# A change to a kernel

A Trainium2 kernel in raw Bass. Each change is traced through the code before it is run; then its result is given, and at the end why.

## The reference

~~~python
import numpy as np
import jax
import jax.numpy as jnp
def _softmax(x, axis=-1):
    return jax.nn.softmax(x, axis=axis)
def _gelu(x):
    return jax.nn.gelu(x, approximate=True)
def _silu(x):
    return jax.nn.silu(x)
def _sigmoid(x):
    return jax.nn.sigmoid(x)
def _layernorm(x, axis=-1, eps=1e-05):
    m = jnp.mean(x, axis=axis, keepdims=True)
    v = jnp.var(x, axis=axis, keepdims=True)
    return (x - m) / jnp.sqrt(v + eps)
def _scatter_add(tgt, idx, src, axis=0):
    return tgt.at[idx].add(src)
def _segment_sum(src, seg, n):
    return jax.ops.segment_sum(src, seg, n)
kernel_name = 'mk_rec_standalone_d1_rec_r8_76b491'
def setup_inputs(seed: int=0):
    np.random.seed(seed)
    _w = jnp.asarray
    def _rec_inputs():
        import jax
        import jax.numpy as jnp
        _rk = jax.random.key(seed)
        r_x = -9.80646e-05 + 1.00041 * jax.random.normal(jax.random.fold_in(_rk, 1), (512, 256), jnp.float32)
        return r_x
    r_x = _rec_inputs()
    def _L0_rec_setup():
        import jax, jax.numpy as jnp
        import numpy as np
        N_FEATURES = 256
        K_DIM = 16
        BATCH = 256
        key = jax.random.key(seed)
        k1, k2, k3 = jax.random.split(key, 3)
        x = jax.random.normal(k1, (BATCH, N_FEATURES), dtype=jnp.float32)
        w = jax.random.normal(k2, (N_FEATURES,), dtype=jnp.float32)
        v = jax.random.normal(k3, (N_FEATURES, K_DIM), dtype=jnp.float32)
        return {'x': x, 'w': w, 'v': v}
    _L0_rec_all = _L0_rec_setup()
    _L0_rec_in = {k: v for k, v in _L0_rec_all.items() if k in ('w', 'v')}
    del _L0_rec_all
    return {'r_x': r_x, 'L0_rec_w': _L0_rec_in['w'], 'L0_rec_v': _L0_rec_in['v']}
def reference(r_x, L0_rec_w, L0_rec_v):
    import jax
    import jax.numpy as jnp
    def _L0_rec_ref(x, w, v):
        import jax, jax.numpy as jnp
        import numpy as np
        N_FEATURES = 256
        K_DIM = 16
        BATCH = 256
        linear = w * x
        vv = v @ v.T
        inter = jnp.einsum('bi,bj,ij->bij', x, x, vv)
        B = x.shape[0]
        return jnp.concatenate([linear, inter.reshape(B, -1)], axis=1)
    y = _L0_rec_ref(r_x, L0_rec_w, L0_rec_v)
    return y
_drawn_inputs = setup_inputs
def setup_inputs(seed=0):
    import zlib
    import numpy as np
    out = dict(_drawn_inputs(seed))
    spreads = {}
    factors = {'L0_rec_w': 3.971}
    for name, (base, spread) in spreads.items():
        noise = np.random.default_rng([zlib.crc32(name.encode()), seed]).standard_normal(out[name].shape)
        drawn = base * np.exp(spread * noise) if base else spread * noise
        out[name] = jnp.asarray(drawn.astype(out[name].dtype))
    for name, factor in factors.items():
        out[name] = (out[name] * factor).astype(out[name].dtype)
    return out
~~~

## The kernel

This version passes the check below.

~~~python
import concourse.bass as bass
from concourse import mybir
from contextlib import ExitStack
def pairwise_interactions(nc: bass.Bass, x: bass.AP, w: bass.AP, v: bass.AP, out: bass.AP):
    fp32 = mybir.dt.float32
    ALU = mybir.AluOpType
    ACT = mybir.ActivationFunctionType
    P = 128
    B, F = x.shape
    K = v.shape[1]
    H = F // P
    CHUNK = 32
    CHUNKS = B // CHUNK
    ROWS = B // P
    BANKS = 8
    DMA = 16
    SLOTS = 8
    PAD = 32
    FOUR = P // PAD
    HEADS = 16
    HEAD_STEPS = FOUR + 1
    HEAD_EACH = FOUR // 2
    PER_HEAD = CHUNK // FOUR
    HEAD_BATCHES = HEADS * FOUR
    TURN_AT = 5
    LINEAR_AT = 12
    TILE = 64
    TILES = P // TILE
    BLOCK = TILE // K
    GROUP = BLOCK * TILES
    GROUPS = (B - HEAD_BATCHES) // GROUP
    RUN = 8
    RUNS = F // RUN
    PER_CHUNK = CHUNK // GROUP
    LOOP = SLOTS
    LOOPS = GROUPS // LOOP
    OUTS = 8
    MID = OUTS // 2
    STEPS = OUTS + 1
    BY_ACT = (0, 3, 4, 6, 7)
    BY_DVE = (1, 2, 5)
    MADE = HEADS * FOUR
    MOVED = HEADS * HEAD_EACH
    linear_out = out[:, 0:F]
    inter_out = out[:, F:F + F * F]
    ctx = ExitStack()
    with ctx:
        def sb(name, shape, dt=fp32):
            return ctx.enter_context(nc.sbuf_tensor(name, shape, dt))
        def sem(name):
            return ctx.enter_context(nc.semaphore(name))
        x_sb = sb("x_sb", [CHUNK, CHUNKS * F])
        x_rows = sb("x_rows", [P, ROWS, F])
        w_rows = sb("w_rows", [P, F])
        linear = sb("linear", [P, ROWS, F])
        ident = sb("ident", [P, P])
        v_sb = sb("v_sb", [P, H, K])
        head_pick = sb("head_pick", [CHUNK, PER_HEAD, P])
        head_v = sb("head_v", [P, H, FOUR, PAD])
        head_vT = sb("head_vT", [P, F])
        sides = [sb(f"sides{n}", [P, F]) for n in range(2)]
        pick = sb("pick", [CHUNK, PER_CHUNK, P])
        block_mask = sb("block_mask", [P, BLOCK])
        v_wide = sb("v_wide", [P, H, GROUP, K])
        vT = sb("vT", [P, F])
        vT_blocks = sb("vT_blocks", [P, F, BLOCK])
        moving = [sb(f"moving{n}", [P, F]) for n in range(2)]
        fixed = [sb(f"fixed{n}", [P, RUN, RUNS, BLOCK]) for n in range(2)]
        inter = sb("inter", [P, SLOTS, TILES, RUN * F])
        bank = [ctx.enter_context(nc.psum_tensor(f"bank{n}", [P, H, F], fp32)) for n in range(BANKS)]
        def head_bank(n, pos):
            return bank[(HEAD_STEPS * n + pos) % BANKS]
        HEAD_TURNED = head_bank(-1, FOUR)
        TURNED = head_bank(TURN_AT + 1, 2)
        def head_out(n):
            return inter[:, n // TILES, n % TILES, :].rearrange("p (e f) -> p e f", e=FOUR)
        def place(o):
            return o if o < MID else o + 1
        def bank_at(i, pos):
            return bank[(STEPS * i + pos) % BANKS]
        v_zeroed = sem("v_zeroed")
        v_repeated = sem("v_repeated")
        v_loaded = sem("v_loaded")
        w_loaded = sem("w_loaded")
        x_first_loaded = sem("x_first_loaded")
        x_loaded = sem("x_loaded")
        x_rows_loaded = sem("x_rows_loaded")
        ident_zeroed = sem("ident_zeroed")
        ident_ready = sem("ident_ready")
        picks_zeroed = sem("picks_zeroed")
        head_pick_ready = sem("head_pick_ready")
        pick_ready = sem("pick_ready")
        mask_step = sem("mask_step")
        mask_ready = sem("mask_ready")
        head_turned = sem("head_turned")
        head_vT_ready = sem("head_vT_ready")
        v_wide_ready = sem("v_wide_ready")
        turned = sem("turned")
        vT_ready = sem("vT_ready")
        blocks_ready = sem("blocks_ready")
        head_spread = sem("head_spread")
        head_sides_ready = sem("head_sides_ready")
        spread = sem("spread")
        sides_ready = sem("sides_ready")
        made = sem("made")
        act_moved = sem("act_moved")
        dve_moved = sem("dve_moved")
        stored = [sem(f"stored{j}") for j in range(SLOTS)]
        early_stored = sem("early_stored")
        linear_made = sem("linear_made")
        linear_stored = sem("linear_stored")
        block = ctx.enter_context(nc.Block())
        @block.sync
        def _(sp):
            sp.dma_start(v_sb[:, :, :], v.rearrange("(h p) k -> p h k", p=P)).then_inc(v_loaded, DMA)
            sp.dma_start(x_sb[:, F:].rearrange("p (c f) -> p c f", f=F),
                         x[CHUNK:B, :].rearrange("(c p) f -> p c f", p=CHUNK)).then_inc(x_loaded, DMA)
            sp.dma_start(x_rows[:, :, :], x.rearrange("(p c) f -> p c f", c=ROWS)).then_inc(x_rows_loaded, DMA)
            def store_head(n, e0, e1, done):
                rows = inter_out[n * FOUR + e0:n * FOUR + e1, :]
                sp.dma_start(rows.rearrange("b (p f) -> p b f", p=P), head_out(n)[:, e0:e1, :]).then_inc(done, DMA)
            sp.wait_ge(act_moved, 1)
            store_head(0, 0, 1, early_stored)
            sp.wait_ge(dve_moved, 1)
            store_head(0, 1, 2, early_stored)
            sp.wait_ge(act_moved, 2)
            store_head(0, 2, 3, early_stored)
            sp.wait_ge(dve_moved, 2)
            store_head(0, 3, 4, stored[0])
            sp.wait_ge(act_moved, 3)
            sp.wait_ge(dve_moved, 3)
            store_head(1, 0, 2, early_stored)
            sp.wait_ge(act_moved, 4)
            sp.wait_ge(dve_moved, 4)
            store_head(1, 2, 4, stored[0])
            for n in range(2, HEADS):
                sp.wait_ge(act_moved, (n + 1) * HEAD_EACH)
                sp.wait_ge(dve_moved, (n + 1) * HEAD_EACH)
                store_head(n, 0, FOUR, stored[n // TILES])
                if n == LINEAR_AT:
                    sp.wait_ge(linear_made, 1)
                    sp.dma_start(linear_out.rearrange("(p c) f -> p c f", c=ROWS), linear[:, :, :]).then_inc(linear_stored, DMA)
            for m in range(GROUPS):
                for h in range(TILES):
                    sp.wait_ge(act_moved, MOVED + m * len(BY_ACT) + (4, 5)[h])
                    sp.wait_ge(dve_moved, MOVED + m * len(BY_DVE) + (2, 3)[h])
                    b = HEAD_BATCHES + m * GROUP + h * BLOCK
                    sp.dma_start(inter_out[b:b + BLOCK, :].rearrange("b (q f) -> q b f", q=RUNS),
                                 inter[:, m % SLOTS, h, :]).then_inc(stored[m % SLOTS], DMA)
            sp.wait_ge(linear_stored, DMA)
            sp.wait_ge(early_stored, 4 * DMA)
            for i in range(SLOTS):
                sp.wait_ge(stored[i], TILES * DMA * (LOOPS + 1))
        @block.gpsimd
        def _(pool):
            pool.memset(ident[:, :], 0.0).then_inc(ident_zeroed, 1)
            pool.wait_ge(ident_zeroed, 1)
            pool.affine_select(out=ident[:, :], in_=ident[:, :], compare_op=ALU.not_equal, fill=1.0,
                               base=0, pattern=[[-1, P]], channel_multiplier=1).then_inc(ident_ready, 1)
            pool.wait_ge(picks_zeroed, 1)
            for g0, g1 in ((0, 2), (2, PER_HEAD)):
                columns = head_pick[:, g0:g1, :].rearrange("p g (e k) -> p (g e) k", k=PAD)
                pool.affine_select(out=columns, in_=columns, compare_op=ALU.not_equal, fill=1.0, base=-FOUR * g0,
                                   pattern=[[-1, (g1 - g0) * FOUR], [0, PAD]],
                                   channel_multiplier=1).then_inc(head_pick_ready, 1)
            pool.wait_ge(v_loaded, DMA)
            pool.tensor_copy(v_wide[:, :, :, :], v_sb[:, :, :].rearrange("p h (a k) -> p h a k", a=1)
                             .to_broadcast([P, H, GROUP, K])).then_inc(v_wide_ready, 1)
            pool.wait_ge(picks_zeroed, 2)
            columns = pick[:, :, :].rearrange("p g (e k) -> p (g e) k", k=K)
            pool.affine_select(out=columns, in_=columns, compare_op=ALU.not_equal, fill=1.0,
                               base=0, pattern=[[-1, CHUNK], [0, K]],
                               channel_multiplier=1).then_inc(pick_ready, 1)
            pool.wait_ge(picks_zeroed, 3)
            for h in range(TILES):
                rows = block_mask[h * TILE:(h + 1) * TILE, :]
                pool.affine_select(out=rows, in_=rows, compare_op=ALU.is_ge, fill=0.0, base=0,
                                   pattern=[[-K, BLOCK]], channel_multiplier=1).then_inc(mask_step, 1)
                pool.wait_ge(mask_step, h + 1)
                pool.affine_select(out=rows, in_=rows, compare_op=ALU.is_ge, fill=0.0, base=K - 1,
                                   pattern=[[K, BLOCK]], channel_multiplier=-1).then_inc(mask_ready, 1)
            pool.wait_ge(mask_ready, TILES)
            pool.wait_ge(w_loaded, DMA)
            pool.wait_ge(x_rows_loaded, DMA)
            pool.tensor_tensor(linear[:, :, :], x_rows[:, :, :],
                               w_rows[:, :].rearrange("p (a f) -> p a f", a=1).to_broadcast([P, ROWS, F]),
                               ALU.mult).then_inc(linear_made, 1)
            pool.wait_ge(vT_ready, 1)
            pool.tensor_tensor(vT_blocks[:, :, :],
                               vT[:, :].rearrange("p (f a) -> p f a", a=1).to_broadcast([P, F, BLOCK]),
                               block_mask[:, :].rearrange("p (a c) -> p a c", a=1).to_broadcast([P, F, BLOCK]),
                               ALU.mult).then_inc(blocks_ready, 1)
        @block.tensor
        def _(pe):
            def spread_head(n, to):
                c = n // PER_HEAD
                pe.matmul(to, head_pick[:, n % PER_HEAD, :], x_sb[:, c * F:(c + 1) * F],
                          start=True, stop=True).then_inc(head_spread, 1)
            def head_group(n):
                if n >= 2:
                    pe.wait_ge(dve_moved, (n - 2) * HEAD_EACH + 1)
                if n < HEADS - 1:
                    if n == 1:
                        pe.wait_ge(head_pick_ready, 2)
                    if n == PER_HEAD - 1:
                        pe.wait_ge(x_loaded, DMA)
                    spread_head(n + 1, head_bank(n, 0)[:, 0, :])
                else:
                    pe.wait_ge(pick_ready, 1)
                    pe.matmul(head_bank(n, 0)[:, 0, :], pick[:, 0, :],
                              x_sb[:, HEAD_BATCHES // CHUNK * F:(HEAD_BATCHES // CHUNK + 1) * F],
                              start=True, stop=True).then_inc(spread, 1)
                pe.wait_ge(head_sides_ready, n + 1)
                for t in range(H):
                    for e in range(FOUR):
                        if t == 0:
                            if e == 0 and n >= 2:
                                pe.wait_ge(act_moved, (n - 1) * HEAD_EACH)
                            if e == 1 and n >= 2:
                                pe.wait_ge(dve_moved, (n - 1) * HEAD_EACH)
                            if e == 1 and n == TURN_AT + 1:
                                pe.wait_ge(vT_ready, 1)
                            if e == 3 and n >= 1:
                                pe.wait_ge(act_moved, n * HEAD_EACH - 1)
                        rows = slice(e * PAD, e * PAD + K)
                        mm = pe.matmul(head_bank(n, 1 + e)[:, t, :], sides[n % 2][rows, t::H], sides[n % 2][rows, :],
                                       start=True, stop=True)
                        if t == H - 1:
                            mm.then_inc(made, 1)
            def wait_bank(r, i, pos, first=False):
                before = STEPS * i + pos - BANKS
                if first and before < 0:
                    n, at = HEADS + before // HEAD_STEPS, before % HEAD_STEPS
                    if at == 0:
                        pe.wait_ge(sides_ready, 1)
                    elif at % 2 == 1:
                        pe.wait_ge(act_moved, n * HEAD_EACH + (at + 1) // 2)
                    else:
                        pe.wait_ge(dve_moved, n * HEAD_EACH + at // 2)
                    return
                m, at = r * LOOP + before // STEPS, before % STEPS
                if at == MID:
                    pe.wait_ge(sides_ready, m + 2)
                else:
                    o = at if at < MID else at - 1
                    if o in BY_ACT:
                        pe.wait_ge(act_moved, MOVED + m * len(BY_ACT) + BY_ACT.index(o) + 1)
                    else:
                        pe.wait_ge(dve_moved, MOVED + m * len(BY_DVE) + BY_DVE.index(o) + 1)
            def spread_next(r, i):
                g = (i + 1) % PER_CHUNK
                c = HEAD_BATCHES // CHUNK + r * (LOOP // PER_CHUNK) + (i + 1) // PER_CHUNK
                pe.matmul(bank_at(i, MID)[:, 0, :], pick[:, g, :], x_sb[:, bass.ds(c * F, F)],
                          start=True, stop=True).then_inc(spread, 1)
            def make_outputs(r, i, two, first, spread_waits=False):
                for t in (0, 1):
                    for h in range(TILES):
                        pos = place(TILES * two + h)
                        if spread_waits and t == 1 and h == TILES - 1:
                            wait_bank(r, i, MID, first)
                        if t == 0:
                            wait_bank(r, i, pos, first)
                        rows = slice(h * TILE, (h + 1) * TILE)
                        mm = pe.matmul(bank_at(i, pos)[:, t, :],
                                       fixed[i % 2][rows, 2 * two + t, :, :].rearrange("p q c -> p (q c)"),
                                       moving[i % 2][rows, :], start=True, stop=True)
                        if t == 1:
                            mm.then_inc(made, 1)
            def make_group(r, i, first, last):
                pe.wait_ge(sides_ready, r * LOOP + i + 1)
                more = not (last and i == LOOP - 1)
                make_outputs(r, i, 0, first)
                make_outputs(r, i, 1, first, more)
                if more:
                    spread_next(r, i)
                make_outputs(r, i, 2, first)
                make_outputs(r, i, 3, first)
            pe.wait_ge(ident_ready, 1)
            pe.wait_ge(v_repeated, 1)
            for h in range(H):
                tr = pe.transpose(HEAD_TURNED[:, 0, h * P:(h + 1) * P],
                                  head_v[:, h, :, :].rearrange("p e k -> p (e k)"), ident[:, :])
            tr.then_inc(head_turned, 1)
            pe.wait_ge(head_pick_ready, 1)
            pe.wait_ge(x_first_loaded, DMA)
            spread_head(0, head_bank(-1, 0)[:, 0, :])
            for n in range(HEADS):
                head_group(n)
                if n == TURN_AT:
                    pe.wait_ge(v_wide_ready, 1)
                    pe.wait_ge(dve_moved, TURN_AT * HEAD_EACH)
                    for h in range(H):
                        tr = pe.transpose(TURNED[:, 0, h * P:(h + 1) * P],
                                          v_wide[:, h, :, :].rearrange("p e k -> p (e k)"), ident[:, :])
                    tr.then_inc(turned, 1)
            for i in range(LOOP):
                make_group(0, i, True, False)
            with pe.Fori(1, LOOPS - 1) as r:
                for i in range(LOOP):
                    make_group(r, i, False, False)
            for i in range(LOOP):
                make_group(LOOPS - 1, i, False, True)
        @block.scalar
        def _(act):
            act.dma_start(x_sb[:, 0:F], x[0:CHUNK, :]).then_inc(x_first_loaded, DMA)
            act.dma_start(w_rows[:, :], w.rearrange("(a f) -> a f", a=1).to_broadcast([P, F])).then_inc(w_loaded, DMA)
            for n in range(HEADS):
                for e in (0, 2):
                    act.wait_ge(made, n * FOUR + (e + 1))
                    act.activation(head_out(n)[:, e, :], head_bank(n, 1 + e)[:, :, :].rearrange("p t f -> p (t f)"),
                                   ACT.Copy).then_inc(act_moved, 1)
                if n == TURN_AT:
                    act.wait_ge(turned, 1)
                    act.activation(vT[:, :], TURNED[:, 0, :], ACT.Copy).then_inc(vT_ready, 1)
            act.wait_ge(early_stored, 4 * DMA)
            def move_group(r, i):
                act.wait_ge(stored[i], (r + 1) * (TILES * DMA))
                for o in BY_ACT:
                    act.wait_ge(made, MADE + (r * LOOP + i) * OUTS + (o + 1))
                    h, two = o % TILES, o // TILES
                    act.activation(inter[:, i, h, two * 2 * F:(two + 1) * 2 * F],
                                   bank_at(i, place(o))[:, :, :].rearrange("p t f -> p (t f)"),
                                   ACT.Copy).then_inc(act_moved, 1)
            with act.Fori(0, LOOPS) as r:
                for i in range(LOOP):
                    move_group(r, i)
        @block.vector
        def _(dve):
            dve.memset(head_v[:, :, :, :], 0.0).then_inc(v_zeroed, 1)
            dve.memset(head_pick[:, :, :], 0.0).then_inc(picks_zeroed, 1)
            dve.memset(pick[:, :, :], 0.0).then_inc(picks_zeroed, 1)
            dve.memset(block_mask[:, :], 1.0).then_inc(picks_zeroed, 1)
            dve.wait_ge(v_zeroed, 1)
            dve.wait_ge(v_loaded, DMA)
            dve.tensor_copy(head_v[:, :, :, 0:K], v_sb[:, :, :].rearrange("p h (a k) -> p h a k", a=1)
                            .to_broadcast([P, H, FOUR, K])).then_inc(v_repeated, 1)
            dve.wait_ge(head_turned, 1)
            dve.tensor_copy(head_vT[:, :], HEAD_TURNED[:, 0, :]).then_inc(head_vT_ready, 1)
            dve.wait_ge(head_vT_ready, 1)
            dve.wait_ge(head_spread, 1)
            dve.tensor_tensor(sides[0][:, :], head_bank(-1, 0)[:, 0, :], head_vT[:, :], ALU.mult).then_inc(head_sides_ready, 1)
            def make_sides(spread_x, n):
                dve.tensor_tensor(moving[n][:, :], spread_x, vT[:, :], ALU.mult)
                dve.tensor_tensor(fixed[n][:, :, :, :].rearrange("p t q c -> p q t c"),
                                  spread_x.rearrange("p (q t a) -> p q t a", t=RUN, a=1).to_broadcast([P, RUNS, RUN, BLOCK]),
                                  vT_blocks[:, :, :].rearrange("p (q t) c -> p q t c", t=RUN),
                                  ALU.mult).then_inc(sides_ready, 1)
            for n in range(HEADS):
                if n >= 1:
                    dve.wait_ge(made, n * FOUR)
                if n < HEADS - 1:
                    dve.wait_ge(head_spread, n + 2)
                    dve.tensor_tensor(sides[(n + 1) % 2][:, :], head_bank(n, 0)[:, 0, :], head_vT[:, :],
                                      ALU.mult).then_inc(head_sides_ready, 1)
                else:
                    dve.wait_ge(vT_ready, 1)
                    dve.wait_ge(blocks_ready, 1)
                    dve.wait_ge(spread, 1)
                    make_sides(head_bank(n, 0)[:, 0, :], 0)
                for e in (1, 3):
                    dve.wait_ge(made, n * FOUR + (e + 1))
                    dve.tensor_copy(head_out(n)[:, e, :],
                                    head_bank(n, 1 + e)[:, :, :].rearrange("p t f -> p (t f)")).then_inc(dve_moved, 1)
            dve.wait_ge(early_stored, 4 * DMA)
            def move_group(r, i, last):
                m = r * LOOP + i
                dve.wait_ge(stored[i], (r + 1) * (TILES * DMA))
                for o in BY_DVE:
                    if o == 5 and not (last and i == LOOP - 1):
                        dve.wait_ge(spread, m + 2)
                        dve.wait_ge(made, MADE + m * OUTS)
                        make_sides(bank_at(i, MID)[:, 0, :], (i + 1) % 2)
                    dve.wait_ge(made, MADE + m * OUTS + (o + 1))
                    h, two = o % TILES, o // TILES
                    dve.tensor_copy(inter[:, i, h, two * 2 * F:(two + 1) * 2 * F],
                                    bank_at(i, place(o))[:, :, :].rearrange("p t f -> p (t f)")).then_inc(dve_moved, 1)
            with dve.Fori(0, LOOPS - 1) as r:
                for i in range(LOOP):
                    move_group(r, i, False)
            for i in range(LOOP):
                move_group(LOOPS - 1, i, True)
_INS = ['r_x', 'L0_rec_w', 'L0_rec_v']
def kernel(**inputs):
    import numpy as _np
    import concourse.bacc as _bacc
    from concourse import mybir as _mybir
    from concourse.bass_utils import run_bass_kernel_spmd as _run
    nc = _bacc.Bacc("TRN2", target_bir_lowering=False, num_devices=1)
    arrays, args = {}, []
    for name in _INS:
        a = _np.ascontiguousarray(inputs[name])
        arrays[f"in_{name}_dram"] = a
        args.append(nc.dram_tensor(f"in_{name}_dram", a.shape, _mybir.dt.from_np(a.dtype), kind="ExternalInput").ap())
    b, f = inputs['r_x'].shape
    args.append(nc.dram_tensor("out_0_dram", (b, f + f * f), _mybir.dt.float32, kind="ExternalOutput").ap())
    pairwise_interactions(nc, *args)
    r = _run(nc, [arrays], core_ids=[0])
    return r.results[0]["out_0_dram"]
~~~

## The check

Each version is built for the chip and then run in the instruction-level simulator with its race detector on. The run must end, and the outputs must be finite and agree with the reference within bounds. A version can fail by a data race, a semaphore race, a deadlock, NaN or inf, wrong values, a read of memory that it has not written, or a refusal by the build. The simulator fills memory that was never written with NaN and refuses most reads of bytes that still belong to an earlier tile.

## Change 1, to the kernel above

~~~diff
--- before.py
+++ after.py
@@ -22,6 +22,8 @@
     HEAD_EACH = FOUR // 2
     PER_HEAD = CHUNK // FOUR
     HEAD_BATCHES = HEADS * FOUR
+    PAIRS = FOUR // 2
+    HALVED = 1
     TURN_AT = 5
     LINEAR_AT = 12
     TILE = 64
@@ -40,7 +42,8 @@
     BY_ACT = (0, 3, 4, 6, 7)
     BY_DVE = (1, 2, 5)
     MADE = HEADS * FOUR
-    MOVED = HEADS * HEAD_EACH
+    MOVED = HALVED + HEADS * HEAD_EACH
+    WARMING = 5
     linear_out = out[:, 0:F]
     inter_out = out[:, F:F + F * F]
     ctx = ExitStack()
@@ -58,6 +61,9 @@
         head_pick = sb("head_pick", [CHUNK, PER_HEAD, P])
         head_v = sb("head_v", [P, H, FOUR, PAD])
         head_vT = sb("head_vT", [P, F])
+        zeros = sb("zeros", [P, P])
+        x_pair = sb("x_pair", [P, PAIRS, F])
+        pair_sides = sb("pair_sides", [P, PAIRS, F])
         sides = [sb(f"sides{n}", [P, F]) for n in range(2)]
         pick = sb("pick", [CHUNK, PER_CHUNK, P])
         block_mask = sb("block_mask", [P, BLOCK])
@@ -68,25 +74,37 @@
         fixed = [sb(f"fixed{n}", [P, RUN, RUNS, BLOCK]) for n in range(2)]
         inter = sb("inter", [P, SLOTS, TILES, RUN * F])
         bank = [ctx.enter_context(nc.psum_tensor(f"bank{n}", [P, H, F], fp32)) for n in range(BANKS)]
+        FIRST_SPREAD, FIRST_HALVES, FIRST_WHOLE, HEAD_TURNED = bank[0], bank[1:5], bank[5:7], bank[7]
+        FIRST_STEPS = BANKS - 1
         def head_bank(n, pos):
-            return bank[(HEAD_STEPS * n + pos) % BANKS]
-        HEAD_TURNED = head_bank(-1, FOUR)
+            return bank[(FIRST_STEPS + HEAD_STEPS * (n - 1) + pos) % BANKS]
         TURNED = head_bank(TURN_AT + 1, 2)
         def head_out(n):
             return inter[:, n // TILES, n % TILES, :].rearrange("p (e f) -> p e f", e=FOUR)
+        def act_count(n, o):
+            return o + 1 if n == 0 and o < 2 else HALVED + n * HEAD_EACH + o // 2 + 1
+        def dve_count(n, o):
+            return o + 1 if n == 0 and o < 2 else HALVED + n * HEAD_EACH + o // 2 + 1
+        def load_pair(engine, k, j):
+            rows = (H if k == 0 else 1) * PAD
+            engine.dma_start(x_pair[j * rows:(j + 1) * rows, k, :],
+                             x[2 * k + j:2 * k + j + 1, :].to_broadcast([rows, F])).then_inc(x_pair_loaded[k], DMA)
         def place(o):
             return o if o < MID else o + 1
         def bank_at(i, pos):
-            return bank[(STEPS * i + pos) % BANKS]
+            return bank[(FIRST_STEPS + HEAD_STEPS * (HEADS - 1) + STEPS * i + pos) % BANKS]
+        idle_zeroed = sem("idle_zeroed")
         v_zeroed = sem("v_zeroed")
         v_repeated = sem("v_repeated")
         v_loaded = sem("v_loaded")
         w_loaded = sem("w_loaded")
+        x_pair_loaded = [sem(f"x_pair_loaded{n}") for n in range(PAIRS)]
         x_first_loaded = sem("x_first_loaded")
         x_loaded = sem("x_loaded")
         x_rows_loaded = sem("x_rows_loaded")
         ident_zeroed = sem("ident_zeroed")
         ident_ready = sem("ident_ready")
+        head_pick_zeroed = sem("head_pick_zeroed")
         picks_zeroed = sem("picks_zeroed")
         head_pick_ready = sem("head_pick_ready")
         pick_ready = sem("pick_ready")
@@ -99,6 +117,7 @@
         vT_ready = sem("vT_ready")
         blocks_ready = sem("blocks_ready")
         head_spread = sem("head_spread")
+        pair_sides_ready = sem("pair_sides_ready")
         head_sides_ready = sem("head_sides_ready")
         spread = sem("spread")
         sides_ready = sem("sides_ready")
@@ -113,29 +132,31 @@
         @block.sync
         def _(sp):
             sp.dma_start(v_sb[:, :, :], v.rearrange("(h p) k -> p h k", p=P)).then_inc(v_loaded, DMA)
+            load_pair(sp, 0, 1)
+            load_pair(sp, 1, 1)
             sp.dma_start(x_sb[:, F:].rearrange("p (c f) -> p c f", f=F),
                          x[CHUNK:B, :].rearrange("(c p) f -> p c f", p=CHUNK)).then_inc(x_loaded, DMA)
             sp.dma_start(x_rows[:, :, :], x.rearrange("(p c) f -> p c f", c=ROWS)).then_inc(x_rows_loaded, DMA)
             def store_head(n, e0, e1, done):
                 rows = inter_out[n * FOUR + e0:n * FOUR + e1, :]
                 sp.dma_start(rows.rearrange("b (p f) -> p b f", p=P), head_out(n)[:, e0:e1, :]).then_inc(done, DMA)
-            sp.wait_ge(act_moved, 1)
-            store_head(0, 0, 1, early_stored)
-            sp.wait_ge(dve_moved, 1)
-            store_head(0, 1, 2, early_stored)
-            sp.wait_ge(act_moved, 2)
+            for j in range(2):
+                sp.wait_ge(act_moved, act_count(0, j))
+                sp.wait_ge(dve_moved, dve_count(0, j))
+                store_head(0, j, j + 1, early_stored)
+            sp.wait_ge(act_moved, act_count(0, 2))
             store_head(0, 2, 3, early_stored)
-            sp.wait_ge(dve_moved, 2)
+            sp.wait_ge(dve_moved, dve_count(0, 3))
             store_head(0, 3, 4, stored[0])
-            sp.wait_ge(act_moved, 3)
-            sp.wait_ge(dve_moved, 3)
+            sp.wait_ge(act_moved, act_count(1, 0))
+            sp.wait_ge(dve_moved, dve_count(1, 1))
             store_head(1, 0, 2, early_stored)
-            sp.wait_ge(act_moved, 4)
-            sp.wait_ge(dve_moved, 4)
+            sp.wait_ge(act_moved, act_count(1, 2))
+            sp.wait_ge(dve_moved, dve_count(1, 3))
             store_head(1, 2, 4, stored[0])
             for n in range(2, HEADS):
-                sp.wait_ge(act_moved, (n + 1) * HEAD_EACH)
-                sp.wait_ge(dve_moved, (n + 1) * HEAD_EACH)
+                sp.wait_ge(act_moved, act_count(n, 2))
+                sp.wait_ge(dve_moved, dve_count(n, 3))
                 store_head(n, 0, FOUR, stored[n // TILES])
                 if n == LINEAR_AT:
                     sp.wait_ge(linear_made, 1)
@@ -157,21 +178,27 @@
             pool.wait_ge(ident_zeroed, 1)
             pool.affine_select(out=ident[:, :], in_=ident[:, :], compare_op=ALU.not_equal, fill=1.0,
                                base=0, pattern=[[-1, P]], channel_multiplier=1).then_inc(ident_ready, 1)
-            pool.wait_ge(picks_zeroed, 1)
-            for g0, g1 in ((0, 2), (2, PER_HEAD)):
+            pool.memset(head_pick[:, 1, :], 0.0).then_inc(ident_zeroed, 1)
+            pool.wait_ge(ident_zeroed, 2)
+            for g0, g1 in ((1, 2), (2, PER_HEAD), (0, 1)):
+                if g0 == 2:
+                    pool.wait_ge(head_pick_zeroed, 2)
+                    pool.wait_ge(v_repeated, 1)
                 columns = head_pick[:, g0:g1, :].rearrange("p g (e k) -> p (g e) k", k=PAD)
                 pool.affine_select(out=columns, in_=columns, compare_op=ALU.not_equal, fill=1.0, base=-FOUR * g0,
                                    pattern=[[-1, (g1 - g0) * FOUR], [0, PAD]],
                                    channel_multiplier=1).then_inc(head_pick_ready, 1)
+            pool.memset(pick[:, :, :], 0.0).then_inc(picks_zeroed, 1)
+            pool.memset(block_mask[:, :], 1.0).then_inc(picks_zeroed, 1)
             pool.wait_ge(v_loaded, DMA)
             pool.tensor_copy(v_wide[:, :, :, :], v_sb[:, :, :].rearrange("p h (a k) -> p h a k", a=1)
                              .to_broadcast([P, H, GROUP, K])).then_inc(v_wide_ready, 1)
-            pool.wait_ge(picks_zeroed, 2)
+            pool.wait_ge(picks_zeroed, 1)
             columns = pick[:, :, :].rearrange("p g (e k) -> p (g e) k", k=K)
             pool.affine_select(out=columns, in_=columns, compare_op=ALU.not_equal, fill=1.0,
                                base=0, pattern=[[-1, CHUNK], [0, K]],
                                channel_multiplier=1).then_inc(pick_ready, 1)
-            pool.wait_ge(picks_zeroed, 3)
+            pool.wait_ge(picks_zeroed, 2)
             for h in range(TILES):
                 rows = block_mask[h * TILE:(h + 1) * TILE, :]
                 pool.affine_select(out=rows, in_=rows, compare_op=ALU.is_ge, fill=0.0, base=0,
@@ -196,13 +223,33 @@
                 c = n // PER_HEAD
                 pe.matmul(to, head_pick[:, n % PER_HEAD, :], x_sb[:, c * F:(c + 1) * F],
                           start=True, stop=True).then_inc(head_spread, 1)
+            def make_first_pair():
+                pe.wait_ge(pair_sides_ready, 1)
+                for e in range(FOUR):
+                    rows, t = slice(e * PAD, (e + 1) * PAD), e % H
+                    mm = pe.matmul(FIRST_HALVES[e][:, 0, :], pair_sides[rows, 0, t::H], pair_sides[rows, 0, :],
+                                   start=True, stop=True)
+                    if t == H - 1:
+                        mm.then_inc(made, 1)
+            def make_second_pair():
+                pe.wait_ge(pair_sides_ready, 2)
+                for t in range(H):
+                    for e in range(2):
+                        rows = slice(e * PAD, (e + 1) * PAD)
+                        mm = pe.matmul(FIRST_WHOLE[e][:, t, :], pair_sides[rows, 1, t::H], pair_sides[rows, 1, :],
+                                       start=True, stop=True)
+                        if t == H - 1:
+                            mm.then_inc(made, 1)
             def head_group(n):
-                if n >= 2:
-                    pe.wait_ge(dve_moved, (n - 2) * HEAD_EACH + 1)
+                if n == 1:
+                    pe.wait_ge(head_vT_ready, 1)
+                else:
+                    pe.wait_ge(dve_moved, dve_count(n - 2, 1))
                 if n < HEADS - 1:
                     if n == 1:
                         pe.wait_ge(head_pick_ready, 2)
                     if n == PER_HEAD - 1:
+                        pe.wait_ge(head_pick_ready, 3)
                         pe.wait_ge(x_loaded, DMA)
                     spread_head(n + 1, head_bank(n, 0)[:, 0, :])
                 else:
@@ -210,19 +257,25 @@
                     pe.matmul(head_bank(n, 0)[:, 0, :], pick[:, 0, :],
                               x_sb[:, HEAD_BATCHES // CHUNK * F:(HEAD_BATCHES // CHUNK + 1) * F],
                               start=True, stop=True).then_inc(spread, 1)
-                pe.wait_ge(head_sides_ready, n + 1)
+                pe.wait_ge(head_sides_ready, n)
                 for t in range(H):
                     for e in range(FOUR):
                         if t == 0:
                             if e == 0 and n >= 2:
-                                pe.wait_ge(act_moved, (n - 1) * HEAD_EACH)
+                                pe.wait_ge(act_moved, act_count(n - 2, 2))
                             if e == 1 and n >= 2:
-                                pe.wait_ge(dve_moved, (n - 1) * HEAD_EACH)
+                                pe.wait_ge(dve_moved, dve_count(n - 2, 3))
                             if e == 1 and n == TURN_AT + 1:
                                 pe.wait_ge(vT_ready, 1)
-                            if e == 3 and n >= 1:
-                                pe.wait_ge(act_moved, n * HEAD_EACH - 1)
-                        rows = slice(e * PAD, e * PAD + K)
+                            if e == 1 and n == 1:
+                                pe.wait_ge(act_moved, act_count(0, 0))
+                            if e == 2 and n == 1:
+                                pe.wait_ge(dve_moved, dve_count(0, 0))
+                            if e == 3 and n == 1:
+                                pe.wait_ge(act_moved, act_count(0, 1))
+                            if e == 3 and n >= 2:
+                                pe.wait_ge(act_moved, act_count(n - 1, 0))
+                        rows = slice(e * PAD, (e + 1) * PAD)
                         mm = pe.matmul(head_bank(n, 1 + e)[:, t, :], sides[n % 2][rows, t::H], sides[n % 2][rows, :],
                                        start=True, stop=True)
                         if t == H - 1:
@@ -234,9 +287,9 @@
                     if at == 0:
                         pe.wait_ge(sides_ready, 1)
                     elif at % 2 == 1:
-                        pe.wait_ge(act_moved, n * HEAD_EACH + (at + 1) // 2)
+                        pe.wait_ge(act_moved, act_count(n, at - 1))
                     else:
-                        pe.wait_ge(dve_moved, n * HEAD_EACH + at // 2)
+                        pe.wait_ge(dve_moved, dve_count(n, at - 1))
                     return
                 m, at = r * LOOP + before // STEPS, before % STEPS
                 if at == MID:
@@ -275,6 +328,9 @@
                     spread_next(r, i)
                 make_outputs(r, i, 2, first)
                 make_outputs(r, i, 3, first)
+            pe.wait_ge(idle_zeroed, 1)
+            for n in range(WARMING):
+                pe.matmul(FIRST_WHOLE[1][:, 0, 0:P], zeros[:, :], zeros[:, :], start=True, stop=True)
             pe.wait_ge(ident_ready, 1)
             pe.wait_ge(v_repeated, 1)
             for h in range(H):
@@ -283,12 +339,14 @@
             tr.then_inc(head_turned, 1)
             pe.wait_ge(head_pick_ready, 1)
             pe.wait_ge(x_first_loaded, DMA)
-            spread_head(0, head_bank(-1, 0)[:, 0, :])
-            for n in range(HEADS):
+            spread_head(1, FIRST_SPREAD[:, 0, :])
+            make_first_pair()
+            make_second_pair()
+            for n in range(1, HEADS):
                 head_group(n)
                 if n == TURN_AT:
                     pe.wait_ge(v_wide_ready, 1)
-                    pe.wait_ge(dve_moved, TURN_AT * HEAD_EACH)
+                    pe.wait_ge(dve_moved, dve_count(TURN_AT - 1, 3))
                     for h in range(H):
                         tr = pe.transpose(TURNED[:, 0, h * P:(h + 1) * P],
                                           v_wide[:, h, :, :].rearrange("p e k -> p (e k)"), ident[:, :])
@@ -302,9 +360,17 @@
                 make_group(LOOPS - 1, i, False, True)
         @block.scalar
         def _(act):
+            load_pair(act, 0, 0)
+            load_pair(act, 1, 0)
             act.dma_start(x_sb[:, 0:F], x[0:CHUNK, :]).then_inc(x_first_loaded, DMA)
             act.dma_start(w_rows[:, :], w.rearrange("(a f) -> a f", a=1).to_broadcast([P, F])).then_inc(w_loaded, DMA)
-            for n in range(HEADS):
+            for j in range(2):
+                act.wait_ge(made, j + 1)
+                act.activation(head_out(0)[:, j, 0:F], FIRST_HALVES[2 * j][:, 0, :], ACT.Copy).then_inc(act_moved, 1)
+            act.wait_ge(made, 3)
+            act.activation(head_out(0)[:, 2, :], FIRST_WHOLE[0][:, :, :].rearrange("p t f -> p (t f)"),
+                           ACT.Copy).then_inc(act_moved, 1)
+            for n in range(1, HEADS):
                 for e in (0, 2):
                     act.wait_ge(made, n * FOUR + (e + 1))
                     act.activation(head_out(n)[:, e, :], head_bank(n, 1 + e)[:, :, :].rearrange("p t f -> p (t f)"),
@@ -326,30 +392,40 @@
                     move_group(r, i)
         @block.vector
         def _(dve):
+            dve.memset(zeros[:, :], 0.0).then_inc(idle_zeroed, 1)
             dve.memset(head_v[:, :, :, :], 0.0).then_inc(v_zeroed, 1)
-            dve.memset(head_pick[:, :, :], 0.0).then_inc(picks_zeroed, 1)
-            dve.memset(pick[:, :, :], 0.0).then_inc(picks_zeroed, 1)
-            dve.memset(block_mask[:, :], 1.0).then_inc(picks_zeroed, 1)
+            dve.memset(head_pick[:, 2:PER_HEAD, :], 0.0).then_inc(head_pick_zeroed, 1)
+            dve.memset(head_pick[:, 0, :], 0.0).then_inc(head_pick_zeroed, 1)
             dve.wait_ge(v_zeroed, 1)
             dve.wait_ge(v_loaded, DMA)
             dve.tensor_copy(head_v[:, :, :, 0:K], v_sb[:, :, :].rearrange("p h (a k) -> p h a k", a=1)
                             .to_broadcast([P, H, FOUR, K])).then_inc(v_repeated, 1)
             dve.wait_ge(head_turned, 1)
+            for k in range(PAIRS):
+                dve.wait_ge(x_pair_loaded[k], 2 * DMA)
+                rows = slice(0, P if k == 0 else 2 * PAD)
+                dve.tensor_tensor(pair_sides[rows, k, :], HEAD_TURNED[rows, 0, :], x_pair[rows, k, :],
+                                  ALU.mult).then_inc(pair_sides_ready, 1)
             dve.tensor_copy(head_vT[:, :], HEAD_TURNED[:, 0, :]).then_inc(head_vT_ready, 1)
-            dve.wait_ge(head_vT_ready, 1)
-            dve.wait_ge(head_spread, 1)
-            dve.tensor_tensor(sides[0][:, :], head_bank(-1, 0)[:, 0, :], head_vT[:, :], ALU.mult).then_inc(head_sides_ready, 1)
             def make_sides(spread_x, n):
                 dve.tensor_tensor(moving[n][:, :], spread_x, vT[:, :], ALU.mult)
                 dve.tensor_tensor(fixed[n][:, :, :, :].rearrange("p t q c -> p q t c"),
                                   spread_x.rearrange("p (q t a) -> p q t a", t=RUN, a=1).to_broadcast([P, RUNS, RUN, BLOCK]),
                                   vT_blocks[:, :, :].rearrange("p (q t) c -> p q t c", t=RUN),
                                   ALU.mult).then_inc(sides_ready, 1)
-            for n in range(HEADS):
-                if n >= 1:
+            dve.wait_ge(head_vT_ready, 1)
+            dve.wait_ge(head_spread, 1)
+            dve.tensor_tensor(sides[1][:, :], FIRST_SPREAD[:, 0, :], head_vT[:, :], ALU.mult).then_inc(head_sides_ready, 1)
+            for j in range(2):
+                dve.wait_ge(made, j + 1)
+                dve.tensor_copy(head_out(0)[:, j, F:2 * F], FIRST_HALVES[2 * j + 1][:, 0, :]).then_inc(dve_moved, 1)
+            dve.wait_ge(made, 4)
+            dve.tensor_copy(head_out(0)[:, 3, :], FIRST_WHOLE[1][:, :, :].rearrange("p t f -> p (t f)")).then_inc(dve_moved, 1)
+            for n in range(1, HEADS):
+                if n >= 2:
                     dve.wait_ge(made, n * FOUR)
                 if n < HEADS - 1:
-                    dve.wait_ge(head_spread, n + 2)
+                    dve.wait_ge(head_spread, n + 1)
                     dve.tensor_tensor(sides[(n + 1) % 2][:, :], head_bank(n, 0)[:, 0, :], head_vT[:, :],
                                       ALU.mult).then_inc(head_sides_ready, 1)
                 else:
~~~

### Trace

1. Hunks in order.
- Constants: PAIRS=2, HALVED=1, MOVED=33, WARMING=5.
- Buffers: `zeros`, `x_pair`, `pair_sides`.
- Banks: named first banks, `head_bank` and `bank_at` offsets, `act_count`/`dve_count`, `load_pair`.
- Semaphores: `idle_zeroed`, `x_pair_loaded[2]`, `head_pick_zeroed`, `pair_sides_ready`.
- SP: two pair loads, new store thresholds.
- Pool: memsets of `head_pick` slot 1, `pick`, `block_mask`; select order 1, 2-7, 0.
- PE: warming, first and second pair, `head_group` from n=1, 32-row operands, changed waits.
- ACT: pair loads, head 0 moves.
- DVE: new memsets, `pair_sides`, head 0 moves, loop from 1.

2. Space. Old per-partition sum: x_sb 16K, x_rows 4K, w 1K, linear 4K, ident 0.5K, v_sb 0.125K, head_pick 4K, head_v 1K, head_vT 1K, sides 2K, pick 2K, v_wide 1K, vT 1K, vT_blocks 4K, moving 2K, fixed 8K, inter 128K, about 179.6K. The additions are 0.5+2+2 = 4.5K, giving about 184K, well under the roughly 208K usable.

3. Pair loads. k=0: rows=64, so j=0 fills partitions 0-63 with x[0] and j=1 fills 64-127 with x[1]. k=1: rows=32, so 0-31 hold x[2] and 32-63 hold x[3]. Two DMAs on different queues share one semaphore. Can a partial count pass? `dve.wait_ge(x_pair_loaded[k], 2 * DMA)` asks for all 32, so both landed. DVE reads `slice(0, 64)` for k=1, exactly what was written.

4. `pair_sides`. HEAD_TURNED (bank 7) holds v transposed at partitions 32e+k, zero for k>=16, because `head_v` is memset and then copied, and the transposes wait `v_repeated`. Each product has one PSUM and one SBUF input, both starting at partition 0: legal. `head_turned` is waited before.

5. First pair. e=0..3 read rows 32e, t=e%2, and write banks 1,2,3,4. e=0,1 are batch 0, rows 2p and 2p+1; e=2,3 are batch 1. `made` rises after e=1 and after e=3. ACT reads `FIRST_HALVES[2*j]` after made>=j+1; is e=0 finished, having no increment? The Trainium skill's TensorE page states that matmuls complete in program order, so e=1's increment covers it. ACT fills columns 0:F and DVE F:2F, matching the store `b (p f) -> p b f`.

6. Second pair. Partitions 0-31 (batch 2) go to bank 5, 32-63 (batch 3) to bank 6; made reaches 3 and 4. Total for head 0 is 4, so MADE=64 holds. Warming wrote bank 6 with a full-height tile: could that be in flight with the row tile at 32? The second pair waits `pair_sides_ready` 2, which follows `head_turned`, incremented by a transpose issued after warming. Ordered. `zeros` is written before `idle_zeroed`.

7. Counts. ACT moves for head 0: 1, 2, then 3; `act_count(0,2)` = 1+0+1+1 = 3. n=1: 4, 5. n=15: `act_count(15,2)` = 1+30+1+1 = 33 = MOVED. DVE is the same: `dve_count(0,3)`=3, `dve_count(15,3)`=33.

8. Bank reuse, head 1. Banks are 7 for the spread, then 0,1,2,3. Bank 7: `head_vT_ready` is on the last DVE read of it, after both pair products. Bank 0 (FIRST_SPREAD): read for `sides[1]`, closed by `head_sides_ready` 1. Bank 1: `act_count(0,0)`=1. Bank 2: `dve_count(0,0)`=1. Bank 3: `act_count(0,1)`=2. Each names the right reader.

9. Head 2. Banks are 4, then 5,6,7,0. Bank 4 (half 3): `dve_count(0,1)`=2. Bank 5: `act_count(0,2)`=3. Bank 6: `dve_count(0,3)`=3. Bank 7 (spread 2): `head_sides_ready` 2. Bank 0: `act_count(1,0)`=4. For general n the step eight earlier is position pos+2 of n-2 or pos-3 of n-1: outputs 1, 2, 3 of n-2, then spread and output 0 of n-1. All five match, through n=15.

10. Turning. TURNED is step 34, bank 2. Its previous user is step 26, n=4 output 3, a DVE move: `dve_count(4,3)`=11, the value waited. Head 5 uses banks 3-7. Head 6's e=1 on bank 2 waits `vT_ready`.

11. Handover to the groups. Head 15 covers steps 77-81; `bank_at(0,0)` is step 7+75 = 82. before=-8 gives n=14, at=2, so `dve_count(14,1)`; -5 gives at=0, `sides_ready` 1; -1 gives n=15, at=4, `dve_count(15,3)`. Later groups use MOVED=33. Eight groups advance 72 steps, a multiple of 8, so loop indices stay valid.

12. `sides` reuse. DVE at n=1 writes `sides[0]` without a `made` wait; is there an earlier reader? None: head 0 used `pair_sides`. At n=2 `sides[1]` waits made 8, all of head 1. `head_spread` at n is n+1: `spread_head(1)` gives 1, `spread_head(2)` gives 2. PE waits `head_sides_ready` n: head 1 needs 1, head 15 needs 15, and DVE makes 1 + 14 = 15.

13. 32-row operands. Rows 16-31 of each quarter are now read. `head_pick` spreads x over all PAD columns and `head_vT` is zero there, so the terms are finite zeros. Starts 0,32,64,96 are legal.

14. Picks. Slot 1: Pool memset, `ident_zeroed` 2, base -4. Slots 2-7: base -8, 24 columns. Slot 0 comes last. DVE memsets of 2-7 and 0 are covered by `head_pick_zeroed` 2. PE reads slot 1 after ready 1, slots 2-7 after 2, slot 0 at n=7 (`spread_head(8)`) after 3. `pick` and `block_mask` are both zeroed or filled on Pool with waits 1 and 2. Each Q7 core takes instructions in order and completion needs all eight, so count 1 means `pick`.

15. Cycles. Pool waits `v_repeated`, which DVE reaches on `v_zeroed` and `v_loaded` alone. PE needs `ident_ready`, set before that Pool wait. DVE's `head_spread` 1 is issued by PE before any pair wait. DVE's made 1-4 need only `pair_sides_ready`, already given. No cycle.

16. Stores. Head 0 issues three early stores and head 1 one, so 4*DMA; `stored[0]` gets two. Head 0's row j waits both halves.

17. Weighing: no fault found. The riskiest accesses are head 1's writes into banks just read as halves, closed by `pe.wait_ge(act_moved, act_count(0, 1))` and its two neighbours. The forecast is a pass.

Verdict before the run: it passes the check (chance of passing: 93 in 100).

### Result

The version passed the check. It also gave the right result on a Trainium2 chip.

## Why change 1 passed

A near version failed with a data race:

~~~text
PsumBankConflict: PSUM bank conflict (core 0): PE WRITE(bank2) and the earlier PE WRITE(bank2) both use PSUM bank 2, partitions 0-31, and nothing orders them: the earlier instruction is PE instruction #10 and engine PE is only synchronized with PE instructions through #7. PSUM collision: two Tensor Engine matmuls from different row tiles (stationary operands at SBUF partitions 32 and 64, tiling mode 32x128) write the same PSUM bank quadrant (partitions 0-127 and 0-127) without ordering. The PE array runs different row tiles of one tiling mode concurrently; on trn2 this is NRT error 1004 (PSUM_COLLISION) at 4 or more fp32 columns per matmul and silently wrong sums at 1-2 columns.
[cut]
~~~

From that version to this one (the hunks that bear on the fault; 6 others are left out):

~~~diff
--- before.py
+++ after.py
@@ -75,12 +75,11 @@
         inter = sb("inter", [P, SLOTS, TILES, RUN * F])
         bank = [ctx.enter_context(nc.psum_tensor(f"bank{n}", [P, H, F], fp32)) for n in range(BANKS)]
+        FIRST_SPREAD, FIRST_HALVES, FIRST_WHOLE, HEAD_TURNED = bank[0], bank[1:5], bank[5:7], bank[7]
+        FIRST_STEPS = BANKS - 1
         def head_bank(n, pos):
-            return bank[(HEAD_STEPS * n + pos) % BANKS]
-        HEAD_TURNED = head_bank(-1, FOUR)
+            return bank[(FIRST_STEPS + HEAD_STEPS * (n - 1) + pos) % BANKS]
         TURNED = head_bank(TURN_AT + 1, 2)
         def head_out(n):
             return inter[:, n // TILES, n % TILES, :].rearrange("p (e f) -> p e f", e=FOUR)
-        def halved_bank(j, t):
-            return head_bank(0, 1 + (j + t) % 2)
         def act_count(n, o):
             return o + 1 if n == 0 and o < 2 else HALVED + n * HEAD_EACH + o // 2 + 1
@@ -224,15 +224,25 @@
                 pe.matmul(to, head_pick[:, n % PER_HEAD, :], x_sb[:, c * F:(c + 1) * F],
                           start=True, stop=True).then_inc(head_spread, 1)
-            def make_pair(k):
-                pe.wait_ge(pair_sides_ready, k + 1)
-                for j in range(2):
-                    for t in range(H):
-                        e = 2 * j + t
+            def make_first_pair():
+                pe.wait_ge(pair_sides_ready, 1)
+                for e in range(FOUR):
+                    rows, t = slice(e * PAD, (e + 1) * PAD), e % H
+                    mm = pe.matmul(FIRST_HALVES[e][:, 0, :], pair_sides[rows, 0, t::H], pair_sides[rows, 0, :],
+                                   start=True, stop=True)
+                    if t == H - 1:
+                        mm.then_inc(made, 1)
+            def make_second_pair():
+                pe.wait_ge(pair_sides_ready, 2)
+                for t in range(H):
+                    for e in range(2):
                         rows = slice(e * PAD, (e + 1) * PAD)
-                        to = halved_bank(j, t) if k == 0 else head_bank(0, 1 + 2 * k + j)
-                        mm = pe.matmul(to[:, t, :], pair_sides[rows, k, t::H], pair_sides[rows, k, :], start=True, stop=True)
-                    mm.then_inc(made, 1)
+                        mm = pe.matmul(FIRST_WHOLE[e][:, t, :], pair_sides[rows, 1, t::H], pair_sides[rows, 1, :],
+                                       start=True, stop=True)
+                        if t == H - 1:
+                            mm.then_inc(made, 1)
             def head_group(n):
-                if n >= 2:
+                if n == 1:
+                    pe.wait_ge(head_vT_ready, 1)
+                else:
                     pe.wait_ge(dve_moved, dve_count(n - 2, 1))
                 if n < HEADS - 1:
@@ -258,7 +268,10 @@
                             if e == 1 and n == TURN_AT + 1:
                                 pe.wait_ge(vT_ready, 1)
+                            if e == 1 and n == 1:
+                                pe.wait_ge(act_moved, act_count(0, 0))
+                            if e == 2 and n == 1:
+                                pe.wait_ge(dve_moved, dve_count(0, 0))
                             if e == 3 and n == 1:
                                 pe.wait_ge(act_moved, act_count(0, 1))
-                                pe.wait_ge(dve_moved, dve_count(0, 1))
                             if e == 3 and n >= 2:
                                 pe.wait_ge(act_moved, act_count(n - 1, 0))
@@ -327,7 +340,7 @@
             pe.wait_ge(head_pick_ready, 1)
             pe.wait_ge(x_first_loaded, DMA)
-            spread_head(1, head_bank(0, 0)[:, 0, :])
-            for k in range(PAIRS):
-                make_pair(k)
+            spread_head(1, FIRST_SPREAD[:, 0, :])
+            make_first_pair()
+            make_second_pair()
             for n in range(1, HEADS):
                 head_group(n)
~~~

The easiest place to break is the first pair of head 0. `make_first_pair` issues four matmuls back to back after a single wait, with `rows` starting at partitions 0, 32, 64 and 96, which are four different row tiles. `FIRST_HALVES[e]` with `bank[1:5]` gives them banks 1, 2, 3 and 4, so no two meet.

The near version used `head_bank(0, 1 + (j + t) % 2)`. Its e=1 (j=0, t=1, partitions 32-63) and e=2 (j=1, t=0, partitions 64-95) both wrote bank 2 with no wait between them. That is the message's pair: stationary operands at 32 and 64, bank 2. Writing different halves, `to[:, t, :]`, did not help, because the conflict is per bank and quadrant.

The rule comes from the message and from the Trainium skill's PSUM page: TensorE writes from different row tiles of one tiling mode into one bank and quadrant need ordering.

`make_second_pair` keeps e=0 in bank 5 and e=1 in bank 6, so both `t` writes to a bank share a row tile. Head 1 reuses banks 1, 2 and 3 with new row tiles, after `act_count(0, 0)`, `dve_count(0, 0)` and `act_count(0, 1)`. Each wait follows a read that itself waited on a `made` count covering the older matmul; for banks 1 and 3 that count comes from the next matmul, which completes later in program order.

The trace in hindsight. Step 5 recorded the deciding fact, banks 1, 2, 3 and 4 for e=0..3, but used it only to ask whether e=0 had finished before its reader. It did not test the four row tiles against each other. The row tile question appears only in step 6, for the warming matmuls in bank 6, and the `t` order of the second pair was not examined. Steps 8 and 9 close the reuse by head 1 and head 2 with the right counts: 1, 1, 2, then 2, 3, 3, 4. The recounts 33, 11, 15 and step 82 hold. The pass agrees with steps 14 and 15 on the picks and on the absence of a cycle. The chip run also gave the right result.

To carry over. When matmuls with contraction rows at different 32-partition starts are issued without waits between them, list the row tile and PSUM bank of each, and check that no two row tiles of one tiling mode share a bank and quadrant, even at disjoint columns.
